# A change to a kernel

A Trainium2 kernel in Tile for eight cores. Each change is traced through the code before it is run; then its result is given, and at the end why.

## The inputs

From the reference program:

~~~python
kernel_name = 'mk_adaln_d1_jaxref_r8_1c12f7'
~~~

The reference program's inputs, by name, type and shape, before any split over the cores:

~~~text
L0_attn_hidden_states: bfloat16 [4, 512, 256]
L0_attn_Wq: bfloat16 [2048, 256]
L0_attn_bq: bfloat16 [2048]
L0_attn_Wk: bfloat16 [2048, 256]
L0_attn_bk: bfloat16 [2048]
L0_attn_Wv: bfloat16 [2048, 256]
L0_attn_bv: bfloat16 [2048]
L0_attn_Wo: bfloat16 [256, 2048]
L0_attn_bo: bfloat16 [256]
L0_ffn_W_fc: bfloat16 [1024, 256]
L0_ffn_W_proj: bfloat16 [256, 1024]
L0_c: bfloat16 [4, 256]
L0_wmod: bfloat16 [256, 1536]
~~~

## The kernel

This version passes the check below. Lines that stand in the diff are not repeated here, as marked.

~~~python
import numpy as np
import ml_dtypes
from concourse import mybir
import concourse.bass as bass
from concourse.libnrt import (
    PhysicalAddress,
    get_dma_mask_from_physical,
    logical_to_physical_core_id,
)
from concourse.masks import make_identity
F = mybir.dt.float32
B = mybir.dt.bfloat16
A = mybir.AluOpType
AF = mybir.ActivationFunctionType
X = mybir.AxisListType.X
# ... lines 16 to 22 stand in the diff
    return {
        "L0_attn_hidden_states": (bat, None, None),
        "L0_c": (bat, None),
        "L0_attn_Wq": ("hbm", None),
        "L0_attn_Wk": ("hbm", None),
        "L0_attn_Wv": ("hbm", None),
        "L0_attn_bq": ("hbm",),
        "L0_attn_bk": ("hbm",),
        "L0_attn_bv": ("hbm",),
        "L0_attn_Wo": (None, "hbm"),
        "L0_ffn_W_fc": (all8, None),
        "L0_ffn_W_proj": (None, all8),
    }
def _tables():
    d = np.arange(0, 128, 2, dtype=np.float32)
    inv = (1.0 / (np.float32(10000.0) ** (d / np.float32(128)))).astype(np.float32)
    fr = inv[:, None] * np.arange(512, dtype=np.float32)[None, :]
    cs = np.stack([np.cos(fr), np.sin(fr)], 1)
    cs = np.concatenate([cs, cs], 0).astype(ml_dtypes.bfloat16)
    sel = np.zeros((2, 128, 2), np.float32)
    sel[0, :, 0] = 1.0
    sel[1, :, 1] = 1.0
    return cs, sel
def kernel(tc, ins, outs):
    nc = tc.nc
    V, S, G, T = nc.vector, nc.scalar, nc.gpsimd, nc.tensor
    cs_np, sel_np = _tables()
    cs_d = nc.inline_tensor(cs_np, name="rope_tab")
    sel_d = nc.inline_tensor(sel_np, name="half_sel")
    x_d = ins["L0_attn_hidden_states"]
    Wq, Wk, Wv, Wo = (ins["L0_attn_W" + n] for n in "qkvo")
    bq, bk, bv, bo = (ins["L0_attn_b" + n] for n in "qkvo")
    Wfc, Wpj = ins["L0_ffn_W_fc"], ins["L0_ffn_W_proj"]
    c_d, wm_d = ins["L0_c"], ins["L0_wmod"]
    with (
        tc.tile_pool(name="const", bufs=1) as cp,
        tc.tile_pool(name="work", bufs=2) as wp,
        tc.tile_pool(name="pss", bufs=2, space=PSUM) as pS,
        tc.tile_pool(name="psp", bufs=2, space=PSUM) as pP,
        tc.tile_pool(name="psc", bufs=1, space=PSUM) as pC,
# ... lines 63 to 80 stand in the diff
        wk = cp.tile([128, 8, 256], B, name="wk")
        wv = cp.tile([128, 8, 256], B, name="wv")
        wo = cp.tile([128, 2, 1024], B, name="wo")
        wq_r = Wq[:, :].rearrange("(h d) i -> d h i", d=128)
# ... lines 85 to 158 stand in the diff
                for two in range(2):
                    ps = pS.tile([128, 2, 512], F, name="pj", tag="sp")
# ... lines 161 to 175 stand in the diff
                for half in range(2):
                    for k in range(2):
# ... lines 178 to 205 stand in the diff
                nh = 2 * np_
                W = 512 // np_
                sp = pS.tile([128, nh, W], F, name="sp", tag="sp")
                for q in range(np_):
                    p = p0 + q
                    for two in range(2):
                        for hh in range(2):
                            b0 = 64 * hh
                            T.matmul(sp[:, hh * np_ + q, 0:w], qk[b0 : b0 + 64, p, two, 0, 128 * j : 128 * j + 128], qk[b0 : b0 + 64, p, two, 1, 0:w], start=(two == 0), stop=False)
                    for hh in range(2):
                        T.matmul(sp[:, hh * np_ + q, 128 * j : w], idt[:], msk[:], start=False, stop=True)
# ... lines 217 to 249 stand in the diff
                    for q in range(nq):
                        for hh in range(2):
# ... lines 252 to 294 stand in the diff
                for k in range(2):
                    T.transpose(hp[:, k], x2[:, 128 * k : 128 * k + 128], idt[:])
# ... lines 297 to 302 stand in the diff
                    for r in range(4 * half, 4 * half + 4):
                        for k in range(2):
                            T.matmul(up[:, r], every[:, r, 128 * k : 128 * k + 128], h2[:, k], start=(k == 0), stop=(k == 1))
# ... lines 306 to 311 stand in the diff
                    T.matmul(gp[:], hq[:, r], hq[:, r], start=(r == 0), stop=(r == 7))
                for r in range(8):
                    T.matmul(fo[:], hq[:, r], w2g[:, r], start=(r == 0), stop=(r == 7))
                jk = wp.tile([128, 128], F, name="jk", tag="jk")
                sq = wp.tile([128, 2], F, name="sq", tag="sq")
# ... lines 317 to 323 stand in the diff
                    b0 = arm.logical % 128 - r
                    phys = [logical_to_physical_core_id(b0 + q, arm.node_id_4, trn_type="TRN2") for q in range(8)]
                    t0 = PhysicalAddress.from_phys(phys[0])
                    if r:
                        cc.remote_dma(fin[:, ci, r], fin[:, ci, 0], remote_sem=s_f[ci], pid=t0.pnc, routing_id=t0.rid, dma_engine_mask=get_dma_mask_from_physical(pa.phys, t0.phys))
                    else:
                        n = sum(bin(get_dma_mask_from_physical(q, t0.phys)).count("1") for q in phys[1:])
                        cc.wait_inc(s_f[ci], n, acquire=[fin[:, ci]])
# ... lines 332 to 436 stand in the diff
~~~

## The check

Each version is built for the chip and then run in the instruction-level simulator with its race detector on. The run must end, and the outputs must be finite and agree with the reference within bounds. A version can fail by a data race, a semaphore race, a deadlock, NaN or inf, wrong values, a read of memory that it has not written, or a refusal by the build. The simulator fills memory that was never written with NaN and refuses most reads of bytes that still belong to an earlier tile. Tile gives a tile its slot at its first write; tiles of one tag take their slots in the order in which the code first writes them, while other ready work may be reordered; a deadlock over slots is found when the kernel is built.

## Change 1, to the kernel above

~~~diff
--- before.py
+++ after.py
@@ -16,7 +16,10 @@
 POOL = mybir.EngineType.Pool
 PSUM = bass.MemoryType.PSUM
 SC = 128.0 ** -0.5
-CHUNKS = [(2, 3), (0, 1)]
+CHUNKS = [(0, 1), (2, 3)]
+ACT = mybir.EngineType.Activation
+DVE = mybir.EngineType.DVE
+PE = mybir.EngineType.PE
 def input_shard_spec():
     all8 = ("core_a", "core_b", "hbm")
     bat = ("core_a", "core_b")
@@ -63,18 +66,8 @@
     ):
         x_sb = cp.tile([128, 4, 256], B, name="x_sb")
         x_r = x_d[0].rearrange("(c p) i -> p c i", p=128)
-        nc.sync.dma_start(out=x_sb[:, 0:2], in_=x_r[:, 0:2])
         cT = cp.tile([128, 2], B, name="cT")
-        nc.scalar.dma_start(out=cT[:], in_=c_d[0].rearrange("(k p) -> p k", p=128), allow_slow_non_contiguous=True)
-        nc.sync.dma_start(out=x_sb[:, 2:4], in_=x_r[:, 2:4])
         rows = cp.tile([24, 128], B, name="rows")
-        for r0, bb in ((0, bq), (8, bk)):
-            for two in range(2):
-                nc.gpsimd.dma_start(
-                    out=rows[r0 + 4 * two : r0 + 4 * two + 4, :].rearrange("p (h d) -> p h d", h=2),
-                    in_=bb[:].rearrange("(p h two d) -> two p h d", h=2, two=2, d=64)[two],
-                )
-        nc.gpsimd.dma_start(out=rows[16:24, :], in_=bv[:].rearrange("(h d) -> h d", d=128))
         wm = cp.tile([128, 2, 1536], B, name="wm")
         wm_r = wm_d[:, :].rearrange("(k p) j -> p k j", p=128)
         wq = cp.tile([128, 8, 256], B, name="wq")
@@ -85,74 +78,89 @@
         wk_r = Wk[:, :].rearrange("(h d) i -> d h i", d=128)
         wv_r = Wv[:, :].rearrange("(h d) i -> d h i", d=128)
         cs = cp.tile([128, 2, 512], B, name="cs")
+        wfc = cp.tile([128, 256], B, name="wfc")
+        wpj = cp.tile([128, 2, 128], B, name="wpj")
+        bo_b = cp.tile([128, 256], B, name="bo_b")
+        sel = cp.tile([128, 2], F, name="sel")
+        pid = nc.sync.partition_id()
+        nc.sync.dma_start(out=x_sb[:, 0:2], in_=x_r[:, 0:2])
+        nc.scalar.dma_start(out=cT[:], in_=c_d[0].rearrange("(k p) -> p k", p=128), allow_slow_non_contiguous=True)
+        nc.sync.dma_start(out=x_sb[:, 2:4], in_=x_r[:, 2:4])
+        nc.scalar.dma_start(out=wk[:, 0:4], in_=wk_r[:, 0:4])
         nc.sync.dma_start(out=wq[:, 0:4], in_=wq_r[:, 0:4])
-        nc.scalar.dma_start(out=wk[:, 0:4], in_=wk_r[:, 0:4])
+        for r0, bb in ((0, bq), (8, bk), (16, bv)):
+            nc.scalar.dma_start(out=rows[r0 : r0 + 8, :], in_=bb[:].rearrange("(h d) -> h d", d=128))
         nc.sync.dma_start(out=wm[:, :, 0:512], in_=wm_r[:, :, 0:512])
+        nc.sync.dma_start(out=wfc[:], in_=Wfc[:, :])
+        nc.sync.dma_start(out=wpj[:], in_=Wpj[:, :].rearrange("(k p) h -> p k h", p=128))
         nc.sync.dma_start(out=cs[:], in_=cs_d[:])
-        nc.sync.dma_start(out=wv[:], in_=wv_r)
         nc.sync.dma_start(out=wq[:, 4:8], in_=wq_r[:, 4:8])
         nc.sync.dma_start(out=wk[:, 4:8], in_=wk_r[:, 4:8])
-        wfc = cp.tile([128, 256], B, name="wfc")
-        wpj = cp.tile([128, 2, 128], B, name="wpj")
-        nc.sync.dma_start(out=wfc[:], in_=Wfc[:, :])
-        nc.sync.dma_start(out=wpj[:], in_=Wpj[:, :].rearrange("(k p) h -> p k h", p=128))
+        nc.sync.dma_start(out=sel[:], in_=sel_d[bass.ds(pid % 2, 1)].rearrange("o p s -> p (o s)"))
+        nc.sync.dma_start(out=wv[:], in_=wv_r)
         nc.sync.dma_start(out=wm[:, :, 512:1536], in_=wm_r[:, :, 512:1536])
+        nc.sync.dma_start(out=bo_b[:], in_=bo[:].rearrange("(o j) -> o j", o=1).to_broadcast([128, 256]))
         nc.sync.dma_start(out=wo[:], in_=Wo[:, :].rearrange("(k p) o -> p k o", p=128))
-        bo_b = cp.tile([128, 256], B, name="bo_b")
-        nc.sync.dma_start(out=bo_b[:], in_=bo[:].rearrange("(o j) -> o j", o=1).to_broadcast([128, 256]))
-        sel = cp.tile([128, 2], F, name="sel")
-        pid = nc.sync.partition_id()
-        nc.sync.dma_start(out=sel[:], in_=sel_d[bass.ds(pid % 2, 1)].rearrange("o p s -> p (o s)"))
-        hf = cp.tile([128, 4], F, name="hf")
-        G.memset(hf[:], -0.5)
-        idt = cp.tile([128, 128], B, name="idt")
-        make_identity(nc, idt[:])
-        msk = cp.tile([128, 128], B, name="msk")
-        G.memset(msk[:], 0.0)
-        G.affine_select(out=msk[:], in_=msk[:], pattern=[[-1, 128]], compare_op=A.is_ge, fill=-1.0e9, base=0, channel_multiplier=1)
-        one1 = cp.tile([1, 128], B, name="one1")
-        G.memset(one1[:], 1.0)
         every = cp.tile([128, 8, 512], B, name="every")
         recv = cp.tile([128, 2, 256], B, name="recv")
         fin = cp.tile([128, 2, 8, 256], B, name="fin")
-        with tc.collective(replica_groups=[list(range(8))], shared_outs=[every[:], recv[:], fin[:]], sems=5) as cc:
+        with (
+            tc.manual_schedule(engines={PE, ACT, DVE, POOL}),
+            tc.collective(replica_groups=[list(range(8))], shared_outs=[every[:], recv[:], fin[:]], sems=5) as cc,
+        ):
             s_w, s_x, s_f = cc.sems[0], cc.sems[1:3], cc.sems[3:5]
+            hf = cp.tile([128, 4], F, name="hf")
+            jnk = cp.tile([1, 2], F, name="jnk")
+            idt = cp.tile([128, 128], B, name="idt")
+            msk = cp.tile([128, 128], B, name="msk")
+            one1 = cp.tile([1, 128], B, name="one1")
+            G.memset(hf[:], -0.5)
+            make_identity(nc, idt[:])
+            V.memset(jnk[:], 1.0)
+            S.activation(jnk[:, 0:1], jnk[:, 1:2], AF.Exp)
+            V.memset(one1[:], 1.0)
             ce = cp.tile([128, 2], F, name="ce")
             sT = cp.tile([128, 2], B, name="sT")
-            S.activation(ce[:], cT[:], AF.Exp, scale=-1.0)
-            V.tensor_scalar(ce[:], ce[:], 1.0, None, A.add)
-            V.reciprocal(ce[:], ce[:])
-            V.tensor_tensor(sT[:], ce[:], cT[:], A.mult)
+            sTb = cp.tile([128, 2, 128], B, name="sTb")
             st = cp.tile([128, 4, 6], F, name="st")
             mv = cp.tile([128, 4, 2], F, name="mv")
             rs = cp.tile([128, 4], F, name="rs")
             ve = cp.tile([128, 4], F, name="ve")
             xn = cp.tile([128, 4, 256], B, name="xn")
+            S.activation(ce[:], cT[:], AF.Exp, scale=-1.0)
             for c in range(4):
                 V.bn_stats(st[:, c], x_sb[:, c])
             for c in range(4):
                 V.bn_aggr(mv[:, c], st[:, c])
             V.tensor_scalar(ve[:], mv[:, :, 1], 1e-5, None, A.add)
-            G.tensor_tensor(rs[:], ve[:], hf[:], A.pow)
+            S.activation(rs[:], ve[:], AF.Sqrt)
+            S.activation(jnk[:, 0:1], jnk[:, 1:2], AF.Exp)
+            V.tensor_scalar(ce[:], ce[:], 1.0, None, A.add)
+            V.reciprocal(ce[:], ce[:])
+            V.tensor_tensor(sT[:], ce[:], cT[:], A.mult)
+            V.reciprocal(rs[:], rs[:])
             for c in range(4):
                 V.tensor_scalar(xn[:, c], x_sb[:, c], mv[:, c, 0:1], rs[:, c : c + 1], A.subtract, A.mult)
+            G.memset(msk[:], 0.0)
+            G.affine_select(out=msk[:], in_=msk[:], pattern=[[-1, 128]], compare_op=A.is_ge, fill=-1.0e9, base=0, channel_multiplier=1)
+            G.memset(fin[:, :, 1:8].bitcast(F), 0.0)
             wT = cp.tile([128, 4, 2, 2, 2, 2, 64], B, name="wT")
             wvT = cp.tile([128, 2, 1024], B, name="wvT")
             woT = cp.tile([128, 8, 256], B, name="woT")
             def wqk_T(p):
-                for wi, w in enumerate((wq, wk)):
+                for wi, w in ((1, wk), (0, wq)):
                     tp = pP.tile([128, 2, 2, 2, 64], B, name="tp", tag="ptp")
                     for k in range(2):
                         for h in range(2):
                             T.transpose(tp[:, k, h].rearrange("p a b -> p (a b)"), w[:, 2 * p + h, 128 * k : 128 * k + 128], idt[:])
                     for k in range(2):
-                        (S.copy if wi else V.tensor_copy)(wT[:, p, wi, k].rearrange("p two h d -> p h two d"), tp[:, k])
+                        (S.copy if k else V.tensor_copy)(wT[:, p, wi, k].rearrange("p two h d -> p h two d"), tp[:, k])
             def wv_T(half):
                 tp = pP.tile([128, 2, 4, 128], B, name="tp", tag="ptp")
                 for k in range(2):
                     for h in range(4):
                         T.transpose(tp[:, k, h], wv[:, 4 * half + h, 128 * k : 128 * k + 128], idt[:])
-                (S.copy if half else V.tensor_copy)(wvT[:, :, 512 * half : 512 * half + 512], tp[:].rearrange("p k h d -> p k (h d)"))
+                V.tensor_copy(wvT[:, :, 512 * half : 512 * half + 512], tp[:].rearrange("p k h d -> p k (h d)"))
             qk = cp.tile([128, 4, 2, 2, 512], B, name="qk")
             def qkproj(p):
                 raw = wp.tile([128, 2, 2, 512], B, name="raw", tag="raw")
@@ -161,15 +169,15 @@
                     for wi in range(2):
                         for k in range(2):
                             T.matmul(ps[:, wi], wT[:, p, wi, k, two].rearrange("p h d -> p (h d)"), hT[:, k], start=(k == 0), stop=(k == 1))
-                    S.activation(raw[:, two, 0], ps[:, 0], AF.Identity, bias=bqs[:, 4 * two + p : 4 * two + p + 1], scale=SC)
-                    S.activation(raw[:, two, 1], ps[:, 1], AF.Identity, bias=rT[:, 8 + 4 * two + p : 9 + 4 * two + p])
+                    S.activation(raw[:, two, 0], ps[:, 0], AF.Identity, bias=bqs[:, two, p : p + 1], scale=SC)
+                    S.activation(raw[:, two, 1], ps[:, 1], AF.Identity, bias=bqk[:, two, 4 + p : 5 + p])
                 t1 = wp.tile([128, 2, 2, 512], B, name="t1", tag="t1")
                 t2 = wp.tile([128, 2, 2, 512], B, name="t2", tag="t2")
-                r4 = raw[:].rearrange("p a b t -> p (a b) t")
-                V.tensor_tensor(t1[:].rearrange("p a b t -> p (a b) t"), r4, cs[:, 0:1].to_broadcast([128, 4, 512]), A.mult)
-                V.tensor_tensor(t2[:].rearrange("p a b t -> p (a b) t"), r4, cs[:, 1:2].to_broadcast([128, 4, 512]), A.mult)
+                for two in range(2):
+                    V.tensor_tensor(t1[:, two], raw[:, two], cs[:, 0:1].to_broadcast([128, 2, 512]), A.mult)
+                    V.tensor_tensor(t2[:, two], raw[:, two], cs[:, 1:2].to_broadcast([128, 2, 512]), A.mult)
+                (G if p else V).tensor_tensor(qk[:, p, 1], t1[:, 1], t2[:, 0], A.add)
                 V.tensor_tensor(qk[:, p, 0], t1[:, 0], t2[:, 1], A.subtract)
-                V.tensor_tensor(qk[:, p, 1], t1[:, 1], t2[:, 0], A.add)
             v_sb = cp.tile([128, 4, 1024], B, name="v_sb")
             def vproj(c):
                 ps = pS.tile([128, 2, 512], F, name="pv", tag="sp")
@@ -178,28 +186,108 @@
                         T.matmul(ps[:, half], hT[:, k, 128 * c : 128 * c + 128], wvT[:, k, 512 * half : 512 * half + 512], start=(k == 0), stop=(k == 1))
                 S.copy(v_sb[:, c], ps[:].rearrange("p a b -> p (a b)"))
             wqk_T(0)
-            rt_ps = pP.tile([128, 1024], B, name="rt_ps", tag="ptp")
-            T.transpose(rt_ps[:, 0:24], rows[:], idt[0:24, 0:24])
-            rT = cp.tile([128, 24], F, name="rT")
-            V.tensor_copy(rT[:], rt_ps[:, 0:24])
-            bqs = cp.tile([128, 8], F, name="bqs")
-            V.tensor_scalar(bqs[:], rT[:, 0:8], SC, None, A.mult)
             m_ps = pC.tile([128, 256], F, name="m_ps", tag="cx")
-            for j in range(4):
-                for k in range(2):
-                    T.matmul(m_ps[:, j : j + 1], wm[:, k, 128 * j : 128 * j + 128], sT[:, k : k + 1], start=(k == 0), stop=(k == 1))
+            for two in range(2):
+                for hh in range(2):
+                    T.matmul(m_ps[64 * hh : 64 * hh + 64, 16 + 8 * two : 24 + 8 * two], rows[:, 64 * two : 64 * two + 64], idt[0:24, hh:16:2], start=True, stop=True)
+            T.matmul(m_ps[:, 32:40], rows[:], idt[0:24, 16:24], start=True, stop=True)
+            bqk = cp.tile([128, 2, 8], F, name="bqk")
+            bqs = cp.tile([128, 2, 8], F, name="bqs")
+            bvb = cp.tile([128, 8], B, name="bvb")
             m1 = cp.tile([128, 4], F, name="m1")
-            V.tensor_copy(m1[:, 0:2], m_ps[:, 0:2])
-            V.tensor_scalar(m1[:, 2:4], m_ps[:, 2:4], 1.0, None, A.add)
             hT = cp.tile([128, 2, 512], B, name="hT")
             h_ps = pP.tile([128, 2, 512], B, name="h_ps", tag="ptp")
             for c in range(4):
                 for k in range(2):
                     T.transpose(h_ps[:, k, 128 * c : 128 * c + 128], xn[:, c, 128 * k : 128 * k + 128], idt[:])
+            for j in range(4):
+                for k in range(2):
+                    T.matmul(m_ps[:, j : j + 1], wm[:, k, 128 * j : 128 * j + 128], sT[:, k : k + 1], start=(k == 0), stop=(k == 1))
+            V.tensor_copy(m1[:, 0:2], m_ps[:, 0:2])
+            V.tensor_scalar(m1[:, 2:4], m_ps[:, 2:4], 1.0, None, A.add)
             V.tensor_scalar(hT[:, 0], h_ps[:, 0], m1[:, 2:3], m1[:, 0:1], A.mult, A.add)
             S.activation(hT[:, 1], h_ps[:, 1], AF.Identity, bias=m1[:, 1:2], scale=m1[:, 3:4])
-            items = [(3, 0, 1), (3, 1, 1), (3, 2, 1), (3, 3, 1), (2, 0, 1), (2, 1, 1), (2, 2, 1), (2, 3, 1), (1, 0, 2), (1, 2, 2), (0, 0, 4)]
-            state = {}
+            mb = m_ps[:, 16:32].rearrange("p (a b) -> p a b", a=2)
+            V.tensor_copy(bqk[:], mb)
+            V.tensor_scalar(bqs[:], mb, SC, None, A.mult)
+            V.tensor_copy(bvb[:], m_ps[:, 32:40])
+            V.tensor_copy(sTb[:], sT[:, :, None].to_broadcast([128, 2, 128]))
+            tern = cp.tile([128, 2, 256], B, name="tern")
+            mine = cp.tile([128, 512], B, name="mine")
+            def ternary(n):
+                src = (wfc[:], wpj[:].rearrange("p k h -> p (k h)"))[n]
+                g4 = lambda t: t.rearrange("p (g e) -> p g e", g=4)
+                s4 = wp.tile([128, 4], F, name="s4", tag="s4")
+                sb = wp.tile([128, 4], B, name="sb4", tag="sb4")
+                th = wp.tile([128, 2, 4], F, name="th", tag="th")
+                pos = wp.tile([128, 256], B, name="pos", tag="pos")
+                neg = wp.tile([128, 256], B, name="neg", tag="neg")
+                V.tensor_reduce(s4[:], g4(src), X, A.add, apply_absolute_value=True)
+                V.tensor_scalar(sb[:], s4[:], 1.0 / 64.0, 1e-8, A.mult, A.max)
+                V.tensor_scalar(th[:, 0], sb[:], 0.501953125, None, A.mult)
+                V.tensor_scalar(th[:, 1], sb[:], -0.501953125, None, A.mult)
+                V.tensor_tensor(g4(pos[:]), g4(src), th[:, 0, :, None].to_broadcast([128, 4, 64]), A.is_gt)
+                V.tensor_tensor(g4(neg[:]), g4(src), th[:, 1, :, None].to_broadcast([128, 4, 64]), A.is_lt)
+                G.tensor_tensor(pos[:], pos[:], neg[:], A.subtract)
+                G.tensor_tensor(g4(tern[:, n]), g4(pos[:]), sb[:, :, None].to_broadcast([128, 4, 64]), A.mult)
+            def gather_w():
+                tt_ps = pP.tile([128, 4, 128], B, name="tt_ps", tag="ptp")
+                for k in range(2):
+                    T.transpose(tt_ps[:, k], tern[:, 0, 128 * k : 128 * k + 128], idt[:])
+                    T.transpose(tt_ps[:, 2 + k], tern[:, 1, 128 * k : 128 * k + 128], idt[:])
+                S.copy(mine[:], tt_ps[:].rearrange("p a b -> p (a b)"))
+                inc = cc.remote_dma_broadcast_einops(every[:], mine[:], remote_sem=s_w, repeat="R p f -> S p R f")
+                cc.wait_inc(s_w, inc, acquire=[every[:]])
+            gg = cp.tile([128, 2, 256], B, name="gg")
+            m2 = cp.tile([128, 4], F, name="m2")
+            gr = cp.tile([128, 512], F, name="gr")
+            gm = cp.tile([128, 512], F, name="gm")
+            be = cp.tile([1, 256], B, name="be")
+            def gates():
+                g_ps = pS.tile([128, 2, 512], F, name="g_ps", tag="sp")
+                for gi, j0 in ((0, 512), (1, 1280)):
+                    for k in range(2):
+                        T.matmul(g_ps[:, 0, 256 * gi : 256 * gi + 256], sTb[:, k], wm[:, k, j0 : j0 + 256], start=(k == 0), stop=(k == 1))
+                for j in range(4):
+                    for k in range(2):
+                        T.matmul(g_ps[:, 1, j : j + 1], wm[:, k, 768 + 128 * j : 768 + 128 * j + 128], sT[:, k : k + 1], start=(k == 0), stop=(k == 1))
+                S.activation(gr[:], g_ps[:, 0], AF.Copy, scale=-1.0)
+                V.tensor_copy(m2[:, 0:2], g_ps[:, 1, 0:2])
+                V.tensor_scalar(m2[:, 2:4], g_ps[:, 1, 2:4], 1.0, None, A.add)
+                V.scalar_tensor_tensor(gm[:], g_ps[:, 0], 0.25, gr[:], A.max, A.max)
+                V.tensor_scalar(gr[:], g_ps[:, 0], 0.0, 2.0, A.is_ge, A.mult)
+                V.scalar_tensor_tensor(gg[:].rearrange("p a b -> p (a b)"), gr[:], 1.0, gm[:], A.subtract, A.mult)
+            def wo_T(hh):
+                tp = pP.tile([128, 4, 256], B, name="tp", tag="ptp")
+                for h in range(4):
+                    for k in range(2):
+                        T.transpose(tp[:, h, 128 * k : 128 * k + 128], wo[:, k, 128 * (4 * hh + h) : 128 * (4 * hh + h) + 128], idt[:])
+                V.tensor_tensor(woT[:, 4 * hh : 4 * hh + 4], tp[:], gg[:, 0:1].to_broadcast([128, 4, 256]), A.mult)
+            def bias_row():
+                be_ps = pC.tile([128, 256], F, name="be_ps", tag="cx")
+                for h in range(8):
+                    T.matmul(be_ps[0:1, 0:256], bvb[:, h : h + 1], woT[:, h], start=(h == 0), stop=(h == 7))
+                V.tensor_copy(be[:], be_ps[0:1, 0:256])
+            bases = [cp.tile([128, 256], F, name=f"base{ci}") for ci in range(2)]
+            gbo = cp.tile([128, 256], F, name="gbo")
+            def base_x(ci):
+                ja, jb = CHUNKS[ci]
+                tmp = wp.tile([128, 256], F, name="tmp", tag="tmp")
+                G.tensor_tensor(bases[ci][:], x_sb[:, ja], sel[:, 0:1].to_broadcast([128, 256]), A.mult)
+                G.tensor_tensor(tmp[:], x_sb[:, jb], sel[:, 1:2].to_broadcast([128, 256]), A.mult)
+                G.tensor_tensor(bases[ci][:], bases[ci][:], tmp[:], A.add)
+            def base_bo():
+                G.tensor_tensor(gbo[:], gg[:, 0], bo_b[:], A.mult)
+                for ci in range(2):
+                    G.tensor_tensor(bases[ci][:], bases[ci][:], gbo[:], A.add)
+            w2g = cp.tile([128, 8, 256], B, name="w2g")
+            def w2g_half(h):
+                G.tensor_tensor(w2g[:, 4 * h : 4 * h + 4], every[:, 4 * h : 4 * h + 4, 256:512], gg[:, 1:2].to_broadcast([128, 4, 256]), A.mult)
+            items = [(1, 0, 2), (1, 2, 2), (0, 0, 4), (2, 0, 1), (2, 1, 1), (2, 2, 1), (2, 3, 1), (3, 0, 1), (3, 1, 1), (3, 2, 1), (3, 3, 1)]
+            N = len(items)
+            Ps, Ls, Pns, PTs = {}, {}, {}, {}
+            cts = {}
+            fs = {}
             def scores(i):
                 j, p0, np_ = items[i]
                 w = 128 * (j + 1)
@@ -217,33 +305,36 @@
                 nm = wp.tile([128, 8], F, name="nm", tag="nm", bufs=4)
                 V.tensor_reduce(nm[:, 0:nh], sp[:, :, 0:w], X, A.max, negate=True)
                 P = wp.tile([128, nh, W], B, name="P", tag="P", bufs=3)
-                Pn = wp.tile([128, nh, W], B, name="Pn", tag="Pn", bufs=3)
                 l = wp.tile([128, 8], F, name="l", tag="l", bufs=4)
                 for h in range(nh):
                     S.activation(P[:, h, 0:w], sp[:, h, 0:w], AF.Exp, bias=nm[:, h : h + 1], accum_out=l[:, h : h + 1])
+                Ps[i], Ls[i] = P, l
+            def norm(i, eng):
+                j, p0, np_ = items[i]
+                w, nh, W = 128 * (j + 1), 2 * np_, 512 // np_
+                P, l = Ps[i], Ls[i]
+                Pn = wp.tile([128, nh, W], B, name="Pn", tag="Pn", bufs=3)
                 V.reciprocal(l[:, 0:nh], l[:, 0:nh])
-                G.tensor_tensor(Pn[:, :, 0:w], P[:, :, 0:w], l[:, 0:nh, None].to_broadcast([128, nh, w]), A.mult)
-                state[i] = Pn
+                eng.tensor_tensor(Pn[:, :, 0:w], P[:, :, 0:w], l[:, 0:nh, None].to_broadcast([128, nh, w]), A.mult)
+                Pns[i] = Pn
             def transp(i):
                 j, p0, np_ = items[i]
                 nh, nb = 2 * np_, j + 1
-                Pn = state[i]
+                Pn = Pns[i]
                 tp = pP.tile([128, nh, 4 // np_, 128], B, name="ptp", tag="ptp")
                 for h in range(nh):
                     for b in range(nb):
                         T.transpose(tp[:, h, b], Pn[:, h, 128 * b : 128 * b + 128], idt[:])
                 PT = wp.tile([128, nh, 4 // np_, 128], B, name="PT", tag="PT", bufs=2)
                 V.tensor_copy(PT[:, :, 0:nb], tp[:, :, 0:nb])
-                state[i] = PT
+                PTs[i] = PT
             def context(i):
                 j, p0, np_ = items[i]
                 nb = j + 1
-                PT = state[i]
+                PT = PTs[i]
                 if p0 == 0:
-                    op = pC.tile([128, 256], F, name="op", tag="op")
-                    state["op", j] = op
-                    T.matmul(op[:], one1[:], be[:], start=True, stop=False)
-                op = state["op", j]
+                    cts[j] = wp.tile([128, 8, 128], B, name="ct", tag="ct")
+                ct = cts[j]
                 for q0 in range(0, np_, 2):
                     nq = min(2, np_)
                     cx = pC.tile([128, 2 * nq, 128], F, name="cx", tag="cx")
@@ -252,43 +343,50 @@
                             h = 2 * (p0 + q0 + q) + hh
                             for b in range(nb):
                                 T.matmul(cx[:, 2 * q + hh], v_sb[:, b, 128 * h : 128 * h + 128], PT[:, hh * np_ + q0 + q, b], start=(b == 0), stop=(b == nb - 1))
-                    cxs = wp.tile([128, 2 * nq, 128], B, name="cxs", tag="cxs", bufs=3)
-                    S.copy(cxs[:], cx[:])
-                    for q in range(2 * nq):
-                        h = 2 * (p0 + q0) + q
-                        T.matmul(op[:], cxs[:, q], woT[:, h], start=False, stop=(h == 7))
-                if p0 + np_ == 4:
-                    finish_tile(j)
-            def finish_tile(j):
-                ci = 0 if j >= 2 else 1
-                ja, jb = CHUNKS[ci]
-                op = state["op", j]
+                    S.copy(ct[:, 2 * (p0 + q0) : 2 * (p0 + q0) + 2 * nq], cx[:])
+            def out_proj(j):
+                ci = j // 2
+                ix = j - CHUNKS[ci][0]
+                ct = cts[j]
+                op = pC.tile([128, 256], F, name="op", tag="op")
+                T.matmul(op[:], one1[:], be[:], start=True, stop=False)
+                for h in range(8):
+                    T.matmul(op[:], ct[:, h], woT[:, h], start=False, stop=(h == 7))
+                own, oth = sel[:, ix : ix + 1], sel[:, 1 - ix : 2 - ix]
                 base = bases[ci]
-                if j == jb:
+                if ("snd0", ci) not in fs:
                     snd0 = wp.tile([128, 256], F, name="snd0", tag="snd0")
-                    state["snd0", ci] = snd0
-                    V.tensor_scalar(snd0[:], op[:], sel[:, 0:1], None, A.mult)
-                    V.scalar_tensor_tensor(base[:], op[:], sel[:, 1:2], base[:], A.mult, A.add)
+                    fs["snd0", ci] = snd0
+                    V.tensor_scalar(snd0[:], op[:], oth, None, A.mult)
+                    V.scalar_tensor_tensor(base[:], op[:], own, base[:], A.mult, A.add)
                     return
                 snd = wp.tile([128, 256], B, name="snd", tag="snd")
-                V.scalar_tensor_tensor(snd[:], op[:], sel[:, 1:2], state["snd0", ci][:], A.mult, A.add)
+                V.scalar_tensor_tensor(snd[:], op[:], oth, fs["snd0", ci][:], A.mult, A.add)
                 for arm in tc.SwitchCoreId([POOL], n=128):
                     pa = arm.pa
                     cc.remote_dma(recv[:, ci], snd[:], remote_sem=s_x[ci], pid=pa.pnc ^ 1, routing_id=pa.rid, dma_engine_mask=get_dma_mask_from_physical(pa.phys, pa.phys ^ 1))
                 cc.wait_inc(s_x[ci], 16, acquire=[recv[:, ci]])
-                V.scalar_tensor_tensor(base[:], op[:], sel[:, 0:1], base[:], A.mult, A.add)
+                V.scalar_tensor_tensor(base[:], op[:], own, base[:], A.mult, A.add)
+            def rstd(dst, src, last):
+                if last:
+                    S.activation(dst, src, AF.Sqrt)
+                    V.reciprocal(dst, dst)
+                else:
+                    G.tensor_tensor(dst, src, hf[:, 0:1], A.pow)
+            def ffn_a(ci):
                 x1 = wp.tile([128, 256], F, name="x1", tag="x1")
-                V.tensor_tensor(x1[:], base[:], recv[:, ci], A.add)
-                state["x1", ci] = x1
-            def ffn(ci):
-                x1 = state["x1", ci]
+                V.tensor_tensor(x1[:], bases[ci][:], recv[:, ci], A.add)
                 st2 = wp.tile([128, 6], F, name="st2", tag="st2")
                 mv2 = wp.tile([128, 2], F, name="mv2", tag="mv2")
                 ve2 = wp.tile([128, 2], F, name="ve2", tag="ve2")
                 V.bn_stats(st2[:], x1[:])
                 V.bn_aggr(mv2[:], st2[:])
                 V.tensor_scalar(ve2[:, 0:1], mv2[:, 1:2], 1e-5, None, A.add)
-                G.tensor_tensor(ve2[:, 1:2], ve2[:, 0:1], hf[:, 0:1], A.pow)
+                rstd(ve2[:, 1:2], ve2[:, 0:1], ci == 1)
+                fs["x1", ci], fs["ln", ci] = x1, (mv2, ve2)
+            def ffn_b(ci):
+                x1 = fs["x1", ci]
+                mv2, ve2 = fs["ln", ci]
                 x2 = wp.tile([128, 256], B, name="x2", tag="x2")
                 V.tensor_scalar(x2[:], x1[:], mv2[:, 0:1], ve2[:, 1:2], A.subtract, A.mult)
                 hp = pP.tile([128, 2, 128], B, name="hp", tag="ptp")
@@ -297,6 +395,9 @@
                 h2 = wp.tile([128, 2, 128], B, name="h2", tag="h2")
                 V.tensor_scalar(h2[:, 0], hp[:, 0], m2[:, 2:3], m2[:, 0:1], A.mult, A.add)
                 S.activation(h2[:, 1], hp[:, 1], AF.Identity, bias=m2[:, 1:2], scale=m2[:, 3:4])
+                fs["h2", ci] = h2
+            def ffn_c(ci):
+                h2 = fs["h2", ci]
                 hq = wp.tile([128, 8, 128], B, name="hq", tag="hq")
                 up = pS.tile([128, 8, 128], F, name="up", tag="sp")
                 for half in range(2):
@@ -306,6 +407,9 @@
                     rl = wp.tile([128, 4, 128], B, name="rl", tag="rl")
                     S.activation(rl[:], up[:, 4 * half : 4 * half + 4], AF.Relu)
                     V.tensor_tensor(hq[:, 4 * half : 4 * half + 4], rl[:], rl[:], A.mult)
+                fs["hq", ci] = hq
+            def ffn_d(ci):
+                x1, hq = fs["x1", ci], fs["hq", ci]
                 gp = pC.tile([128, 128], F, name="gp", tag="cx")
                 fo = pC.tile([128, 256], F, name="fo", tag="op")
                 for r in range(8):
@@ -317,7 +421,11 @@
                 V.tensor_tensor(jk[:], gp[:], idt[:], A.mult)
                 V.reduce_sum(sq[:, 0:1], jk[:], axis=X)
                 V.tensor_scalar(sq[:, 0:1], sq[:, 0:1], 1.0 / 1024.0, 1.1920928955078125e-07, A.mult, A.add)
-                G.tensor_tensor(sq[:, 1:2], sq[:, 0:1], hf[:, 0:1], A.pow)
+                rstd(sq[:, 1:2], sq[:, 0:1], ci == 1)
+                fs["fo", ci] = (fo, sq)
+            def ffn_e(ci):
+                x1 = fs["x1", ci]
+                fo, sq = fs["fo", ci]
                 V.scalar_tensor_tensor(fin[:, ci, 0], fo[:], sq[:, 1:2], x1[:], A.mult, A.add)
                 for arm in tc.SwitchCoreId([POOL], n=512):
                     pa, r = arm.pa, arm.logical % 8
@@ -332,105 +440,89 @@
                 j0 = CHUNKS[ci][0]
                 o_r = outs[0].rearrange("b (c p) i -> p b c i", p=128)
                 f_r = fin[:, ci].rearrange("p (b h) i -> p b h i", h=2)
-                for h, eng in enumerate((nc.sync, nc.scalar)):
+                for h, eng in enumerate((nc.sync, nc.scalar if ci else nc.sync)):
                     eng.dma_start(out=o_r[:, :, j0 + h], in_=f_r[:, :, h])
             qkproj(0)
+            ternary(0)
+            ternary(1)
             wqk_T(1)
             qkproj(1)
+            gather_w()
+            wqk_T(2)
             wv_T(0)
             wv_T(1)
+            scores(0)
+            qkproj(2)
+            base_x(0)
+            wqk_T(3)
             vproj(0)
             vproj(1)
-            scores(0)
-            wqk_T(2)
-            qkproj(2)
+            norm(0, G)
+            qkproj(3)
+            gates()
             vproj(2)
             vproj(3)
+            base_x(1)
+            base_bo()
+            wo_T(0)
+            wo_T(1)
             scores(1)
-            wqk_T(3)
-            qkproj(3)
-            sTb = cp.tile([128, 2, 128], B, name="sTb")
-            V.tensor_copy(sTb[:], sT[:, :, None].to_broadcast([128, 2, 128]))
-            g_ps = pS.tile([128, 2, 512], F, name="g_ps", tag="sp")
-            for gi, j0 in ((0, 512), (1, 1280)):
-                for k in range(2):
-                    T.matmul(g_ps[:, 0, 256 * gi : 256 * gi + 256], sTb[:, k], wm[:, k, j0 : j0 + 256], start=(k == 0), stop=(k == 1))
-            for j in range(4):
-                for k in range(2):
-                    T.matmul(g_ps[:, 1, j : j + 1], wm[:, k, 768 + 128 * j : 768 + 128 * j + 128], sT[:, k : k + 1], start=(k == 0), stop=(k == 1))
-            gr = cp.tile([128, 512], F, name="gr")
-            gm = cp.tile([128, 512], F, name="gm")
-            gg = cp.tile([128, 2, 256], B, name="gg")
-            m2 = cp.tile([128, 4], F, name="m2")
-            V.tensor_copy(m2[:, 0:2], g_ps[:, 1, 0:2])
-            V.tensor_scalar(m2[:, 2:4], g_ps[:, 1, 2:4], 1.0, None, A.add)
-            S.activation(gr[:], g_ps[:, 0], AF.Copy, scale=-1.0)
-            V.scalar_tensor_tensor(gm[:], g_ps[:, 0], 0.25, gr[:], A.max, A.max)
-            V.tensor_scalar(gr[:], g_ps[:, 0], 0.0, 2.0, A.is_ge, A.mult)
-            V.scalar_tensor_tensor(gg[:].rearrange("p a b -> p (a b)"), gr[:], 1.0, gm[:], A.subtract, A.mult)
-            tern = cp.tile([128, 2, 256], B, name="tern")
-            src = [wfc[:], wpj[:].rearrange("p k h -> p (k h)")]
-            for n in range(2):
-                s4 = wp.tile([128, 4], F, name="s4", tag="s4")
-                V.tensor_reduce(s4[:], src[n].rearrange("p (g e) -> p g e", g=4), X, A.add, apply_absolute_value=True)
-                sb = wp.tile([128, 4], B, name="sb4", tag="sb4")
-                V.tensor_scalar(sb[:], s4[:], 1.0 / 64.0, 1e-8, A.mult, A.max)
-                th = wp.tile([128, 4], F, name="th", tag="th")
-                V.tensor_scalar(th[:], sb[:], 0.501953125, None, A.mult)
-                thn = wp.tile([128, 4], F, name="thn", tag="thn")
-                V.tensor_scalar(thn[:], sb[:], -0.501953125, None, A.mult)
-                pos = wp.tile([128, 256], B, name="pos", tag="pos")
-                neg = wp.tile([128, 256], B, name="neg", tag="neg")
-                w3 = src[n].rearrange("p (g e) -> p g e", g=4)
-                g4 = lambda t: t.rearrange("p (g e) -> p g e", g=4)
-                V.tensor_tensor(g4(pos[:]), w3, th[:, :, None].to_broadcast([128, 4, 64]), A.is_gt)
-                V.tensor_tensor(g4(neg[:]), w3, thn[:, :, None].to_broadcast([128, 4, 64]), A.is_lt)
-                G.tensor_tensor(pos[:], pos[:], neg[:], A.subtract)
-                G.tensor_tensor(g4(tern[:, n]), g4(pos[:]), sb[:, :, None].to_broadcast([128, 4, 64]), A.mult)
-            tt_ps = pP.tile([128, 4, 128], B, name="tt_ps", tag="ptp")
-            for k in range(2):
-                T.transpose(tt_ps[:, k], tern[:, 0, 128 * k : 128 * k + 128], idt[:])
-                T.transpose(tt_ps[:, 2 + k], tern[:, 1, 128 * k : 128 * k + 128], idt[:])
-            mine = cp.tile([128, 512], B, name="mine")
-            S.copy(mine[:], tt_ps[:].rearrange("p a b -> p (a b)"))
-            inc = cc.remote_dma_broadcast_einops(every[:], mine[:], remote_sem=s_w, repeat="R p f -> S p R f")
-            cc.wait_inc(s_w, inc, acquire=[every[:]])
-            for hh in range(2):
-                tp = pP.tile([128, 4, 256], B, name="tp", tag="ptp")
-                for h in range(4):
-                    for k in range(2):
-                        T.transpose(tp[:, h, 128 * k : 128 * k + 128], wo[:, k, 128 * (4 * hh + h) : 128 * (4 * hh + h) + 128], idt[:])
-                V.tensor_tensor(woT[:, 4 * hh : 4 * hh + 4], tp[:], gg[:, 0:1].to_broadcast([128, 4, 256]), A.mult)
-            bvb = cp.tile([128, 8], B, name="bvb")
-            V.tensor_copy(bvb[:], rT[:, 16:24])
-            be_ps = pC.tile([128, 256], F, name="be_ps", tag="cx")
-            for h in range(8):
-                T.matmul(be_ps[0:1, 0:256], bvb[:, h : h + 1], woT[:, h], start=(h == 0), stop=(h == 7))
-            be = cp.tile([1, 256], B, name="be")
-            V.tensor_copy(be[:], be_ps[0:1, 0:256])
-            gbo = cp.tile([128, 256], F, name="gbo")
-            G.tensor_tensor(gbo[:], gg[:, 0], bo_b[:], A.mult)
-            bases = []
-            for ci, (ja, jb) in enumerate(CHUNKS):
-                base = cp.tile([128, 256], F, name=f"base{ci}")
-                tmp = wp.tile([128, 256], F, name="tmp", tag="tmp")
-                G.tensor_tensor(base[:], x_sb[:, ja], sel[:, 0:1].to_broadcast([128, 256]), A.mult)
-                G.tensor_tensor(tmp[:], x_sb[:, jb], sel[:, 1:2].to_broadcast([128, 256]), A.mult)
-                G.tensor_tensor(base[:], base[:], tmp[:], A.add)
-                G.tensor_tensor(base[:], base[:], gbo[:], A.add)
-                bases.append(base)
-            G.memset(fin[:, :, 1:8], 0.0)
-            w2g = cp.tile([128, 8, 256], B, name="w2g")
-            n = len(items)
+            bias_row()
+            scores(2)
+            norm(1, G)
             transp(0)
-            for i in range(n):
-                if i + 2 < n:
-                    scores(i + 2)
-                if i + 1 < n:
-                    transp(i + 1)
-                if i == 5:
-                    G.tensor_tensor(w2g[:], every[:, :, 256:512], gg[:, 1:2].to_broadcast([128, 8, 256]), A.mult)
-                context(i)
-                if i == 8:
-                    ffn(0)
-            ffn(1)
+            w2g_half(0)
+            scores(3)
+            norm(2, G)
+            context(0)
+            transp(1)
+            w2g_half(1)
+            scores(4)
+            norm(3, G)
+            context(1)
+            transp(2)
+            out_proj(1)
+            scores(5)
+            norm(4, G)
+            context(2)
+            transp(3)
+            out_proj(0)
+            scores(6)
+            norm(5, G)
+            context(3)
+            transp(4)
+            ffn_a(0)
+            scores(7)
+            norm(6, G)
+            context(4)
+            transp(5)
+            ffn_b(0)
+            scores(8)
+            norm(7, G)
+            context(5)
+            ffn_c(0)
+            transp(6)
+            scores(9)
+            norm(8, G)
+            context(6)
+            transp(7)
+            ffn_d(0)
+            out_proj(2)
+            scores(10)
+            norm(9, G)
+            context(7)
+            transp(8)
+            norm(10, V)
+            S.activation(jnk[:, 0:1], jnk[:, 1:2], AF.Sqrt)
+            context(8)
+            transp(9)
+            ffn_e(0)
+            context(9)
+            transp(10)
+            context(10)
+            out_proj(3)
+            ffn_a(1)
+            ffn_b(1)
+            ffn_c(1)
+            ffn_d(1)
+            ffn_e(1)
~~~

### Trace

1. The diff, hunk by hunk.
 - Constants: `CHUNKS` is swapped; engine names ACT, DVE and PE are added.
 - Loads: moved and reordered. `rows` is now loaded as plain `(h d)` rows for bq, bk and bv.
 - Set-up: `tc.manual_schedule(engines={PE, ACT, DVE, POOL})` wraps the body. `jnk` is new, `rs` comes from Sqrt plus reciprocal, and the `fin` memset uses a float view.
 - `wqk_T`, `wv_T`, `qkproj`: changed copy engines, split rope products, biases from `bqs`/`bqk`.
 - Biases: five small matmuls into `m_ps` (tag `cx`) columns 16 to 39 replace the transpose through `rt_ps`.
 - Helpers: `ternary`, `gather_w`, `gates`, `wo_T`, `bias_row`, `base_x`, `base_bo`, `w2g_half`.
 - Attention: `items` reordered; `norm` split from `scores`; contexts go to `ct` (tag `ct`, 2 slots); `out_proj` takes `op` (pool `pC`, tag `op`).
 - FFN: split into `ffn_a` to `ffn_e`. `fo` (pool `pC`, tag `op`) is written in `ffn_d` and read in `ffn_e`.
 - Tail: a hand-written sequence of calls.

2. Do the new bias matmuls give the values that `qkproj` wants? `rows[:, 64*two : 64*two+64]` is K=24, M=64, and `idt[0:24, hh:16:2]` has 8 columns. Column n selects row `hh + 2n`. For n=0..3 that is bq head 2n+hh; for n=4..7 it is bk head 2(n-4)+hh. The result lands on partitions 64·hh+d. `wT` orders its columns `(h d)`, so projection output partitions are also 64·h+d. `bqs[:, two, p]` and `bqk[:, two, 4+p]` match. Columns 32..39 hold bv by head, which `bvb` copies. Values agree.

3. Does `start=True` in `m_ps` destroy an open group? The Trainium skill's PSUM page states that such a matmul clears the written bits, not data, of the bank in its quadrants. Each bias matmul is a complete group, and each `j` pair k=0, k=1 is adjacent. No group is open when another starts.

4. Do the chunk indices still fit? For ci=0, `out_proj(1)` runs first: ix=1, own=`sel[:,1]`, oth=`sel[:,0]`. Then `out_proj(0)` has own=`sel[:,0]`, oth=`sel[:,1]`. On an even core `snd` carries tile 1 and `base` keeps tile 0; the odd core does the reverse. `base_x` weighs `ja` by `sel[:,0]` and `jb` by `sel[:,1]`, which agrees. For ci=1, tiles 2 then 3 run in the other order and the `("snd0", ci)` test covers that.

5. Are names written before their first read? `jnk` is set by `V.memset` before the first activation. `hT` is written before `qkproj(0)`. `sTb` is written before `gates`, `gg` before `base_bo` and `wo_T`, `be` in `bias_row` before `out_proj(1)`. `v_sb` blocks 0 to 3 are complete before `context(0)`. All are covered.

6. With four engines under `manual_schedule`, the order of the calls becomes the order on each queue, as its name and engine set say; its code is not printed. Slot reuse therefore has to be checked against call order.
 - `P`, 3 slots: `scores(3)` needs P(0) free; `norm(0)` is earlier. At the end, `scores(10)` needs P(7), read by `norm(7)`, earlier.
 - `Pn`, 3 slots: `norm(3)` needs Pn(0), read by `transp(0)`, earlier. `norm(10)` needs Pn(7), read by `transp(7)`, earlier.
 - `PT`, 2 slots: `transp(2)` needs PT(0), read by `context(0)`, earlier; `transp(10)` needs PT(8), read by `context(8)`, earlier.
 - `ct`, 2 slots: tile 2 takes tile 1's slot after `out_proj(1)`; tile 3 starts in `context(7)`, after `out_proj(0)`.
 - `sp`, 2 slots: every projection, `g_ps` and `up` is read out inside its own helper; scores tiles inside `scores`.
 - `cx`, 1 slot: `m_ps`, `be_ps`, each `cx` and `gp` are read before the next one's first write. `gp(0)` is read by the `jk` product inside `ffn_d`, before `context(7)`.

7. Tag `op` remains. The pool line is `tc.tile_pool(name="psc", bufs=1, space=PSUM) as pC`, so the tag has one slot. Its users in call order are op(1), op(0), fo(0), op(2), op(3), fo(1). op(1) is read by two DVE instructions inside `out_proj(1)`, and op(0) likewise inside `out_proj(0)`; both end before the next first write. fo(0) is first written in `ffn_d(0)` by `T.matmul(fo[:], hq[:, r], w2g[:, r], ...)`. Where is its last reader? `ffn_d` only stores it: `fs["fo", ci] = (fo, sq)`. The reader is in `ffn_e`: `V.scalar_tensor_tensor(fin[:, ci, 0], fo[:], sq[:, 1:2], x1[:], A.mult, A.add)`.

8. The tail around it reads `ffn_d(0)`, `out_proj(2)`, `scores(10)`, `norm(9, G)`, `context(7)`, `transp(8)`, `norm(10, V)`, the Sqrt on `jnk`, `context(8)`, `transp(9)`, `ffn_e(0)`. So op(2) claims the single slot while fo(0) still waits for a reader nine entries later.
 - PE: `T.matmul(op[:], one1[:], be[:], start=True, stop=False)` in `out_proj(2)` must wait for fo(0) to be released, hence for the DVE instruction of `ffn_e(0)`.
 - DVE: before `ffn_e(0)` come `V.tensor_scalar(snd0[:], op[:], oth, None, A.mult)` and the `base` update of `out_proj(2)`, both of which read op(2).
 - op(2) is not produced until PE passes its wait.

9. Can the cycle be broken by running `ffn_e(0)` early? Its operands are ready: fo(0), `sq` and `x1` do not depend on op(2). A free scheduler could lift it. Here DVE is in the `manual_schedule` set, so `ffn_e(0)` stays behind the `snd0` product. PE is pinned too, so `out_proj(2)` cannot slide behind. Besides, `scores(10)`, `transp(8)` and `transp(9)` on PE sit behind the blocked matmul, and `norm(10, V)`, which also precedes `ffn_e(0)` on DVE, needs the result of `scores(10)`. This second path closes the same cycle.

10. Could `fo` live elsewhere? `gp` uses tag `cx` and `fo` uses tag `op`; no `bufs=` override appears on either `fo` or `op`. All eight banks are spoken for: `sp` takes 2×2, `ptp` 2×1, `cx` 1, `op` 1. No spare slot is hidden. For ci=1, `out_proj(3)` precedes `ffn_d(1)`, and `ffn_e(1)` follows it directly, so only chunk 0 is affected.

11. Remaining places, briefly. Pool operands stay in SBUF: `base_bo`, `w2g_half`, `norm` and `ternary` read no PSUM. In `rstd` with `last` true, Sqrt then reciprocal gives the same quantity as the power -0.5. The remote waits are paired as before: `s_w` once, `s_x` and `s_f` once per chunk.

12. The one fault is the slot cycle of steps 7 to 9. It does not depend on timing: PE waits for fo(0)'s release, the release waits for a DVE instruction, and that instruction stands behind readers of what PE has not written. Slot deadlocks are found at build, ahead of any run. The forecast is a deadlock on tag `op`; the residual doubt is that `manual_schedule` itself is not printed.

Verdict before the run: it deadlocks (chance of passing: 6 in 100).

### Result

The version deadlocked.

~~~text
concourse.bass_interp.DeadlockException: Deadlock detected!
Tile op_1102 (needed by I-1103, InstMatmult from kernel.py::352) is waiting for a slot of tag 'op' (without tag= or offset=, a tile's tag is its name) of pool 'psc' (bufs=1); all of that tag's slots are held by fo_1079.
If the tiles on a line above must be live at the same time, raise bufs= for their tag or give some of them another tag.
Core 0, ins I-1104, InstMatmult from kernel.py::354 deadlocked waiting for instruction I-1103, InstMatmult from kernel.py::352 to start in instruction I-1104
Core 0, ins I-1105, InstMatmult from kernel.py::354 deadlocked waiting for instruction I-1104, InstMatmult from kernel.py::354 to start in instruction I-1105
Core 0, ins I-1106, InstMatmult from kernel.py::354 deadlocked waiting for instruction I-1105, InstMatmult from kernel.py::354 to start in instruction I-1106
Core 0, ins I-1113, InstTensorScalarPtr from kernel.py::360 deadlocked waiting for instruction I-1111, InstMatmult from kernel.py::354 to complete in instruction I-1113
Core 0, ins I-1114, InstTensorScalarPtr from kernel.py::361 deadlocked waiting for instruction I-1113, InstTensorScal
~~~

## Trying a fix

Steps 7 to 9 found this: op_1102 is op(2), wanted by I-1103; fo_1079 is fo(0), holding the `op` slot; I-1113 is the `snd0` product. The message is cut. Moving `out_proj(2)` behind `ffn_e(0)` releases the slot first and costs no bank.

~~~diff
--- before.py
+++ after.py
@@ -508,5 +508,4 @@
             transp(7)
             ffn_d(0)
-            out_proj(2)
             scores(10)
             norm(9, G)
@@ -518,4 +517,5 @@
             transp(9)
             ffn_e(0)
+            out_proj(2)
             context(9)
             transp(10)
~~~

The last reader of fo(0) now precedes the first write of op(2) in call order, and nothing before `ffn_e(0)` needs op(2). `ct` has two slots: tile 3 takes tile 0's, free since `out_proj(0)`, so the later read of tile 2's is harmless. `snd0` and `base` for chunk 1 are still ready before `out_proj(3)`. The main risk is a value fault or race that the deadlock hid, since the change is large; passing is likely. Chance of passing: 82 in 100.

The patched version passed the check.

The build and the run both pass, so the one-slot order closes and no second fault shows in the simulator; the patched version was not run on a chip. The patch removes the fault itself. It gives up the early place of `out_proj(2)`. Chunk 1 needs no mending, since `ffn_e(1)` directly follows `ffn_d(1)`.

## Why change 1 failed

A new tile of a tag waits until a slot is free; the message states it. That `manual_schedule` holds the written order on each listed engine is read from its name, and the result agrees.

In the earlier kernel, which shares the tag too, `ffn(ci)` held the write and the read of `fo` together. No manual schedule stopped ready work from moving, and `ffn(0)`, called while the next `op` was still accumulating, relied on that freedom.

On a chip. The build stops while the instructions are being ordered, so no program exists and nothing reaches a chip.

The trace in hindsight. The cause reached is the real one, and steps 7 to 9 decided it. The PSUM bank count of step 10 and the `P`, `Pn`, `PT` and `ct` slot reuse of step 6 hold when recounted. Step 6 rested on an unprinted `manual_schedule`, inferred from its name; the result supports that reading, since a free scheduler could have lifted `ffn_e(0)`. The second path, through `norm(10, V)`, is sound but does not show in the printed message. The patched version differs only in where `out_proj(2)` stands, and its pass bears out the closed steps on biases, chunk indices and the other tags.

To carry over. When a helper is split so that a pool tile is written in one call and read in a later one, list every first write of its tag between the two calls. With one slot and a fixed engine order, any such write whose own readers precede the old tile's reader on the same engine is a deadlock. So is one that has behind it, on its own engine, an instruction that the old tile's reader must wait for, directly or through other engines.
